# Router gate path: fp32 transposes and fp32 gate matmuls in place of fp16 high/low pairs

A Trainium2 kernel in raw Bass, reviewed for correctness before it was run.

## The reference

~~~python
import numpy as np
import jax
import jax.numpy as jnp
def _softmax(x, axis=-1):
    return jax.nn.softmax(x, axis=axis)
def _gelu(x):
    return jax.nn.gelu(x, approximate=True)
def _silu(x):
    return jax.nn.silu(x)
def _sigmoid(x):
    return jax.nn.sigmoid(x)
def _layernorm(x, axis=-1, eps=1e-05):
    m = jnp.mean(x, axis=axis, keepdims=True)
    v = jnp.var(x, axis=axis, keepdims=True)
    return (x - m) / jnp.sqrt(v + eps)
def _scatter_add(tgt, idx, src, axis=0):
    return tgt.at[idx].add(src)
def _segment_sum(src, seg, n):
    return jax.ops.segment_sum(src, seg, n)
kernel_name = 'mk_macaron_d1_jaxref_r8_ac37a9'
def setup_inputs(seed: int=0):
    np.random.seed(seed)
    _w = jnp.asarray
    def _L0_attn_setup():
        import jax, jax.numpy as jnp
        import numpy as np
        D_MODEL = 128
        NUM_HEADS = 16
        D_K = D_MODEL // NUM_HEADS
        BATCH, SEQ = (2, 256)
        key = jax.random.key(seed)
        k = jax.random.split(key, 5)
        std = np.sqrt(2.0 / (D_MODEL + D_MODEL)).astype(np.float32)
        return {'x': jax.random.normal(k[0], (BATCH, SEQ, D_MODEL), dtype=jnp.float32), 'WQ': jax.random.normal(k[1], (D_MODEL, D_MODEL), dtype=jnp.float32) * std, 'WK': jax.random.normal(k[2], (D_MODEL, D_MODEL), dtype=jnp.float32) * std, 'WV': jax.random.normal(k[3], (D_MODEL, D_MODEL), dtype=jnp.float32) * std, 'WO': jax.random.normal(k[4], (D_MODEL, D_MODEL), dtype=jnp.float32) * std}
    _L0_attn_in = _L0_attn_setup()
    def _L0_ffn_setup():
        import jax, jax.numpy as jnp
        import numpy as np
        B, T, D, H, E, TOPK = (2, 256, 128, 256, 8, 2)
        key = jax.random.key(seed)
        ks = jax.random.split(key, 5)
        s_in = 1.0 / np.sqrt(D)
        s_hid = 1.0 / np.sqrt(H)
        return {'x': jax.random.normal(ks[0], (B, T, D), dtype=jnp.float32), 'gate_w': jax.random.normal(ks[1], (E, D), dtype=jnp.float32) * s_in, 'w1': jax.random.normal(ks[2], (E, H, D), dtype=jnp.float32) * s_in, 'w2': jax.random.normal(ks[3], (E, D, H), dtype=jnp.float32) * s_hid, 'w3': jax.random.normal(ks[4], (E, H, D), dtype=jnp.float32) * s_in}
    _L0_ffn_in = _L0_ffn_setup()
    _d = {'L0_attn_x': _L0_attn_in['x'], 'L0_attn_WQ': _L0_attn_in['WQ'], 'L0_attn_WK': _L0_attn_in['WK'], 'L0_attn_WV': _L0_attn_in['WV'], 'L0_attn_WO': _L0_attn_in['WO'], 'L0_ffn_gate_w': _L0_ffn_in['gate_w'], 'L0_ffn_w1': _L0_ffn_in['w1'], 'L0_ffn_w2': _L0_ffn_in['w2'], 'L0_ffn_w3': _L0_ffn_in['w3']}
    _x0 = _d['L0_attn_x']
    _d['L0_attn_x'] = jax.random.normal(jax.random.fold_in(jax.random.key(seed), 1), (16, 256, 128), dtype=_x0.dtype)
    del _x0
    return _d
def reference(L0_attn_x, L0_attn_WQ, L0_attn_WK, L0_attn_WV, L0_attn_WO, L0_ffn_gate_w, L0_ffn_w1, L0_ffn_w2, L0_ffn_w3):
    def _L0_attn_ref(x, WQ, WK, WV, WO):
        import jax, jax.numpy as jnp
        import numpy as np
        D_MODEL = 128
        NUM_HEADS = 16
        D_K = D_MODEL // NUM_HEADS
        BATCH, SEQ = (2, 256)
        B, S, E = x.shape
        mask = jnp.where(jnp.triu(jnp.ones((S, S), dtype=bool), k=1), -jnp.inf, 0.0).astype(x.dtype)
        def heads(W):
            return (x @ W).reshape(B, S, NUM_HEADS, D_K).transpose(0, 2, 1, 3)
        Q, K, V = (heads(WQ), heads(WK), heads(WV))
        score = jnp.einsum('bhqd,bhkd->bhqk', Q, K) / jnp.sqrt(jnp.asarray(D_K, x.dtype))
        score = score + mask
        score = score - jnp.max(score, axis=-1, keepdims=True)
        score = jnp.exp(score)
        score = score / jnp.sum(score, axis=-1, keepdims=True)
        out = jnp.einsum('bhqk,bhkd->bhqd', score, V)
        out = out.transpose(0, 2, 1, 3).reshape(B, S, E)
        return out @ WO
    def _L0_ffn_ref(x, gate_w, w1, w2, w3):
        import jax, jax.numpy as jnp
        import numpy as np
        B, T, D, H, E, TOPK = (2, 256, 128, 256, 8, 2)
        b, t, d = x.shape
        flat = x.reshape(-1, d)
        probs = jax.nn.softmax(flat @ gate_w.T, axis=-1)
        weights, idx = jax.lax.top_k(probs, TOPK)
        weights = weights / jnp.sum(weights, axis=-1, keepdims=True)
        combine = jnp.sum(jax.nn.one_hot(idx, E, dtype=flat.dtype) * weights[..., None], axis=1)
        h1 = jnp.einsum('nd,ehd->neh', flat, w1)
        h3 = jnp.einsum('nd,ehd->neh', flat, w3)
        y = jnp.einsum('neh,edh->ned', jax.nn.silu(h1) * h3, w2)
        out = jnp.einsum('ned,ne->nd', y, combine)
        return out.reshape(b, t, d)
    x = L0_attn_x
    x = x + 0.5 * _L0_ffn_ref(_layernorm(x, axis=-1), L0_ffn_gate_w, L0_ffn_w1, L0_ffn_w2, L0_ffn_w3)
    x = x + _L0_attn_ref(_layernorm(x, axis=-1), L0_attn_WQ, L0_attn_WK, L0_attn_WV, L0_attn_WO)
    x = x + 0.5 * _L0_ffn_ref(_layernorm(x, axis=-1), L0_ffn_gate_w, L0_ffn_w1, L0_ffn_w2, L0_ffn_w3)
    return x
_drawn_inputs = setup_inputs
def setup_inputs(seed=0):
    import zlib
    import numpy as np
    out = dict(_drawn_inputs(seed))
    spreads = {}
    factors = {}
    for name, (base, spread) in spreads.items():
        noise = np.random.default_rng([zlib.crc32(name.encode()), seed]).standard_normal(out[name].shape)
        drawn = base * np.exp(spread * noise) if base else spread * noise
        out[name] = jnp.asarray(drawn.astype(out[name].dtype))
    for name, factor in factors.items():
        out[name] = (out[name] * factor).astype(out[name].dtype)
    return out
~~~

## The kernel before

This version passed the check below.

Parts that the change does not touch are left out, as marked.

~~~python
from contextlib import ExitStack
import numpy as np
import concourse.bass as bass
from concourse import mybir
F32 = mybir.dt.float32
F16 = mybir.dt.float16
BF16 = mybir.dt.bfloat16
I32 = mybir.dt.int32
ALU = mybir.AluOpType
ACT = mybir.ActivationFunctionType
AX = mybir.AxisListType
P = 128
D = 128
SEQ = 256
HEADS, DK = 16, 8
E, HID = 8, 256
TILES = 4
GTOK = TILES * P
CHUNKS = E * HID // P
LAG = 3
HG = 4
PAIRS = 8
HALF = 64
PARTS = 5
S_COLS = PARTS * HALF
WSCALE = 256.0
EPS = 1e-5
NEG = -1.0e30
MLIMIT = 60000.0
SM_SCALE = DK ** -0.5
SLOTS = 256
GROUPS = 8
ALL = GROUPS * TILES
R0 = (0, 16, 0, 16)
RT = (12, 16, 16, 10)
SETS, SECOND = 4, 2
D0 = (12, 26)
DT = (4, 6)
BLOCKS = tuple(n // 2 for n in DT)
NT = tuple((2 * n * P + E * (SLOTS - 1)) // SLOTS for n in RT)
NTMAX = max(NT)
RTMAX = max(RT)
ETILES = RTMAX * P // SLOTS
Y_TILE = tuple(sum(NT[:s]) for s in range(SETS))
Y_SECOND = Y_TILE[SECOND]
Y_DENSE = (0, E * BLOCKS[0])
U_TILE = tuple(y + E * BLOCKS[0] for y in Y_TILE)
U_SECOND = U_TILE[SECOND]
U_DENSE = (0, E * BLOCKS[0] + sum(NT))
U_END = U_DENSE[1] + E * BLOCKS[1]
T_DENSE = (0, BLOCKS[0])
A_TILE = tuple(sum(RT[:s]) for s in range(SETS))
D_H = 2
D_HID = 4
D_Y = 2
D_IO = 4
D_YG = 4
D_XT = 6
D_YW = 2
D_S = 1
D_ST = 1
D_PT = 4
D_O = 1
# ... lines 64 to 67 left out
def build_macaron(nc, x_in, w_up1, w_up3, w_down, w_small, out, batches):
# ... lines 69 to 71 left out
    sorted_x = [nc.dram_tensor(f"sorted_x{k}", (rows[k], 2 * D), F16, kind="Internal").ap() for k in range(SETS)]
    qk_rows = [nc.dram_tensor(f"qk_rows{k}", (P, 4, GTOK), F16, kind="Internal").ap() for k in range(2)]
    sorted_y = [nc.dram_tensor(f"sorted_y{k}", (rows[k], D), F32, kind="Internal").ap() for k in range(SETS)]
    ctx = ExitStack()
    with ctx:
        def sb(name, shape, dt):
            return ctx.enter_context(nc.sbuf_tensor(name, shape, dt))
        def sem(name):
            return ctx.enter_context(nc.semaphore(name))
        X = sb("X", [P, groups * TILES * D], F32)
        w1h = sb("w1h", [P, E * HID], F16)
        w1l = sb("w1l", [P, E * HID], F16)
        w3h = sb("w3h", [P, E * HID], F16)
        w3l = sb("w3l", [P, E * HID], F16)
        w2h = sb("w2h", [P, CHUNKS * D], F16)
        w2l = sb("w2l", [P, CHUNKS * D], F16)
        NSMALL = 4 * D + E
        wsh = sb("wsh", [P, NSMALL], F16)
        wsl = sb("wsl", [P, NSMALL], F16)
        wsmall_f = sb("wsmall_f", [P, NSMALL], F32)
        ident = sb("ident", [P, P], F32)
        ident_h = sb("ident_h", [P, P], F16)
        ident_b = sb("ident_b", [P, P], BF16)
        causal = sb("causal", [P, 2, P], BF16)
        causal_t = sb("causal_t", [P, 2, P + HALF], BF16)
        rank = sb("rank", [P, ALL, E], F32)
        earlier = sb("earlier", [P, P], BF16)
        ones_b = sb("ones_b", [P, P], BF16)
        zeros = sb("zeros", [P, 2 * D], F16)
        ones_h = sb("ones_h", [P, 2 * D], F16)
        value_row = sb("value_row", [P, 2 * D // 32, 32], F32)
        bounds = sb("bounds", [P, E, ETILES], F32)
        before = sb("before", [P, E, E], F32)
        tile_no = sb("tile_no", [P, NTMAX, E - 1], F32)
        stats = sb("stats", [P, TILES, 6], F32)
        meanvar = sb("meanvar", [P, TILES, 2], F32)
        var_eps = sb("var_eps", [P, TILES], F32)
        minus_half = sb("minus_half", [P, TILES], F32)
        rstd = sb("rstd", [P, TILES], F32)
        xn = sb("xn", [P, TILES, D], F32)
        xh = sb("xh", [P, 2, GTOK], F16)
        xl = sb("xl", [P, 2, GTOK], F16)
        r_stats = sb("r_stats", [P, GROUPS, TILES, 6], F32)
        r_meanvar = sb("r_meanvar", [P, GROUPS, TILES, 2], F32)
        r_var_eps = sb("r_var_eps", [P, GROUPS, TILES], F32)
        r_rstd = sb("r_rstd", [P, GROUPS, TILES], F32)
        r_shift = sb("r_shift", [P, GROUPS, TILES], F32)
        r_xn = sb("r_xn", [P, 2, TILES, D], F32)
        warm = sb("warm", [P, 2], F32)
        xs = sb("xs", [P, ALL, 2 * D], F16)
        xth = sb("xth", [P, 2, 2, GTOK], F16)
        logit = sb("logit", [P, ALL, E], F32)
        masked = sb("masked", [P, ALL, E], F32)
        score = sb("score", [P, ALL, E], F32)
        hot1 = sb("hot1", [P, ALL, E], F32)
        hot2 = sb("hot2", [P, ALL, E], F32)
        comb = sb("comb", [P, max(DT), E], F32)
        top = sb("top", [P, 6, ALL], F32)
        chosen = sb("chosen", [P, RTMAX + 1, E], BF16)
        over = sb("over", [P, E, ETILES], F32)
        ntiles = sb("ntiles", [P, E], F32)
        shares = sb("shares", [P, E, E], F32)
        start = sb("start", [P, E], F32)
        passed = sb("passed", [P, NTMAX, E - 1], F32)
        expert = sb("expert", [P, NTMAX], F32)
        woffset = sb("woffset", [P, SETS, NTMAX + 1], I32)
# ... lines 138 to 158 left out
        taken = [0]
        def part_of(n, shape, dt=F16):
            size = n * int(np.prod(shape)) // (1 if dt is F32 else 2)
            cols = pt_flat[:, taken[0]:taken[0] + size]
# ... lines 163 to 172 left out
        hidl = part_of(D_HID, [2 * SLOTS])
        xd = part_of(2, [2, SLOTS])
        yw = ot[:, :, :, :].rearrange("p a b c -> p (a b c)")[:, 0:D_YW * 2 * D].rearrange("p (n a) -> p n a", n=D_YW)
        xt_first = part_of(D_XT, [2, SLOTS])
        xt_second = qksplit[:, :, :, :].rearrange("p a b c -> p (a b c)")[:, 0:D_XT * 2 * SLOTS]\
            .rearrange("p (n a b) -> p n a b", n=D_XT, a=2)
        bank = ctx.enter_context(nc.psum_tensor("bank", [P, 8, 512], F32))
        B_H1, B_H3, B_T = 0, 2, 5
        B_Y = 4, 7
        B_S, B_ST, B_O = 0, 2, 5
        B_M0, B_M1 = 6, 7
        t_bank = bank[:, B_T, 0:SLOTS].bitcast(F16)
        def y_half(n):
            return bank[:, B_Y[(n - (U_SECOND if n >= U_SECOND else 0)) % 2], 0:2 * D]
        def rt_bank(g):
            return bank[:, B_H1 + g % 2, :].bitcast(F16)
        def rg_bank(g):
            return bank[:, B_H3 + g % 2, 0:TILES * E]
        x_loaded = [sem(f"x_loaded{g}") for g in range(GROUPS)]
        small_loaded = sem("small_loaded")
        w_loaded = [sem(f"w_loaded{k}") for k in range(12)]
        w_hi = sem("w_hi")
        w_lo = sem("w_lo")
        consts = sem("consts")
        ln_stats = sem("ln_stats")
        ln_mean = sem("ln_mean")
        eps_added = sem("eps_added")
        rstd_done = sem("rstd_done")
        xn_done = sem("xn_done")
        m0_ready = sem("m0_ready")
        m0_hi = sem("m0_hi")
# ... lines 204 to 265 left out
        def hold(eng, what, value):
            eng.wait_ge(what, value)
            eng.sem_inc(held, 1)
        def no_use(eng, use, count):
            if count is m1_freed:
                eng.wait_ge(m1_freed, use)
                eng.wait_ge(m1_ready, use + 1)
            eng.sem_inc(count, 1)
        CONSTS = 22
        block = ctx.enter_context(nc.Block())
        M0_ATT = 2
        FIRST = 10
        ROUTED = FIRST
        assert batches == FIRST + 6
        def m0_route(g):
            return M0_ATT + (6 * g + 15 if g < 4 else (40, 43, 45, 48)[g - 4])
        M0_SUMS = 0, 1, M0_ATT + 37, M0_ATT + 47
# ... lines 283 to 303 left out
        EARLY = 2 * TILES
        ADD_STEPS = RT[1] // 2
        GATHERS = ([(0, t, k) for t in range(RT[0]) for k in range(2)],
# ... lines 307 to 318 left out
        AHEAD = 4
# ... lines 320 to 331 left out
        def _(sp):
            xv = x_in.rearrange("(t p) d -> p t d", p=P)
            Xv = X[:, :].rearrange("p (t d) -> p t d", d=D)
            for g in range(groups):
                sp.dma_start(Xv[:, g * TILES:(g + 1) * TILES, :], xv[:, g * TILES:(g + 1) * TILES, :])\
                    .then_inc(x_loaded[g], 16)
                if g == 0:
                    sp.dma_start(wsmall_f[:, :], w_small).then_inc(small_loaded, 16)
            def fill(k):
                sp.dma_start(sorted_x[k].rearrange("(t p) d -> p t d", p=P),
# ... lines 342 to 458 left out
        def _(pool):
# ... lines 460 to 466 left out
            pool.wait_ge(consts, 4)
            ps.tensor_copy(ident_h[:, :], ident[:, :]).then_inc(consts, 1)
            ps.tensor_copy(ident_b[:, :], ident[:, :]).then_inc(consts, 1)
            def routing_constants():
                ps.iota(rank[:, :, :], pattern=[[0, ALL], [-1, E]], base=E, channel_multiplier=0,
                        allow_small_or_imprecise_dtypes=True).then_inc(consts, 1)
                ps.memset(ones_b[:, :], 1.0).then_inc(consts, 1)
                ps.memset(earlier[:, :], 1.0).then_inc(consts, 1)
                ps.memset(chosen[:, RTMAX, :], 0.0).then_inc(consts, 1)
                ps.memset(before[:, :, :], 1.0).then_inc(consts, 1)
                ps.iota(bounds[:, :, :], pattern=[[0, E], [SLOTS, ETILES]], base=0, channel_multiplier=0,
                        allow_small_or_imprecise_dtypes=True).then_inc(consts, 1)
                ps.iota(tile_no[:, :, :], pattern=[[1, NTMAX], [0, E - 1]], base=0, channel_multiplier=0,
                        allow_small_or_imprecise_dtypes=True).then_inc(consts, 1)
                pool.wait_ge(consts, 13)
                ps.affine_select(out=earlier[:, :], in_=earlier[:, :], compare_op=ALU.is_ge, fill=0.0,
# ... lines 483 to 498 left out
            def layer_norm(n):
# ... lines 500 to 502 left out
                ps.tensor_tensor(rstd[:, :], var_eps[:, :], minus_half[:, :], ALU.pow).then_inc(rstd_done, 1)
            def route_norm(s, g, buf):
                n = GROUPS * s + g
                hold(pool, r_mean, TILES * (n + 1))
# ... lines 507 to 519 left out
            FREE = 12
# ... lines 521 to 527 left out
            def scatter(s, t, pace=None, ks=range(2)):
                if t == 0 and 0 in ks:
                    pool.wait_ge(rows_done, s + 1)
                    pool.wait_ge(xs_lo, GROUPS * (s // SECOND) + -(-(R0[s] + RT[s]) // TILES))
                    pool.wait_ge(zeroed[s], 16)
                for k in ks:
                    if pace is not None:
                        pace(2 * t + k)
                    ps.indirect_dma_start(
                        out=sorted_x[s],
                        out_offset=bass.IndirectOffsetOnAxis(ap=row[:, s, k, t:t + 1], axis=0),
                        in_=xs[:, R0[s] + t, :], in_offset=None).then_inc(scattered[s], 16)
            def gather(s, t, ks=range(2)):
                if t == 0 and 0 in ks:
# ... lines 542 to 564 left out
            def clamp(b, q):
                part = negmax[:, q % 2].rearrange("p h a s -> p s (h a)")
                hold(pool, m_combined, 3 * (b + 1))
                ps.tensor_scalar(negmax_h[:, q % 2], part[:, 0:PARTS + 1:PARTS, :],
                                 -MLIMIT, MLIMIT, ALU.max, ALU.min).then_inc(clamp_done, 1)
            def step(b, q, G, scores=True, ln=True, gathers=(), route=None, scatters=(None, ())):
                first, moments = scatters
                for slot in range(PAIRS):
# ... lines 573 to 598 left out
                scatter(3, d // 2, ks=[d % 2])
            for d, (s, t, k) in enumerate(GATHERS[1]):
                pool.wait_ge(y_ready, done(gather_unit(1, d), D_HID))
                gather(s, t, [k])
        @block.scalar
        def _(act):
            s_ = nc.scalar
            act.sem_inc(silu_done, D_H)
            act.sem_inc(hi_done, D_H)
            act.sem_inc(y_copied, D_Y)
            for q in range(D_IO):
                act.sem_inc(y_stored[q], 16)
            act.sem_inc(exp_done, D_ST)
            act.sem_inc(o_copied, D_O)
            act.wait_ge(small_loaded, 16)
            s_.activation(wsh[:, :], wsmall_f[:, :], ACT.Copy, scale=WSCALE).then_inc(w_hi, 1)
            def x_high(use, par):
                act.wait_ge(m0_ready, done(use))
                s_.activation(xh[:, par, :], bank[:, B_M0, :], ACT.Copy).then_inc(m0_hi, 1)
            def normalise_first(g):
                act.wait_ge(r_scaled, g + 1)
                if g >= 2:
                    act.wait_ge(xs_lo, g - 1)
                for t in range(TILES):
                    s_.activation(r_xn[:, g % 2, t, :], X[:, (TILES * g + t) * D:(TILES * g + t + 1) * D], ACT.Identity,
                                  bias=r_shift[:, g, t:t + 1], scale=r_rstd[:, g, t:t + 1])\
                        .then_inc(r_xn_first, 1)
            def rows_high(s, g):
                if s == 0:
                    act.wait_ge(r_xn_first, TILES * (g + 1))
                else:
                    act.wait_ge(r_xn_done, TILES * (g + 1))
                s_.activation(xs[:, bass.ds(TILES * g, TILES), 0:D], r_xn[:, g % 2], ACT.Copy)\
                    .then_inc(xs_hi, 1)
            def transposed_first(g):
                act.wait_ge(rt_ready, g + 1)
                if g >= 2:
                    act.wait_ge(rg_ready, g - 1)
                s_.activation(xth[:, g % 2].rearrange("p a b -> p (a b)"), rt_bank(g), ACT.Copy)\
                    .then_inc(rt_copied, 1)
            def transposed(g):
                act.wait_ge(m0_ready, done(m0_route(g)))
                s_.activation(xth[:, 0].rearrange("p a b -> p (a b)"), bank[:, B_M0, :].bitcast(F16),
                              ACT.Copy).then_inc(m0_freed, 1)
            def tanh(n, t0, count):
                act.wait_ge(gate_diff, n + 1)
                s_.activation(top[:, 5, t0:t0 + count], top[:, 4, t0:t0 + count], ACT.Tanh, scale=0.5 / WSCALE)\
                    .then_inc(gate_tanh, 1)
            def block_copy(p, m):
                k = T_DENSE[p] + m
                act.wait_ge(t_ready, done(k))
                if k >= 2:
                    act.wait_ge(h3_ready, done(block_end(k - 2)))
                s_.activation(xd[:, k % 2].rearrange("p a b -> p (a b)"), t_bank, ACT.Copy)\
                    .then_inc(t_copied, 1)
            def hidden(n):
                act.wait_ge(h1_ready, done(n))
                act.wait_ge(prod_done, freed(n))
                s_.activation(silu[:, n % D_H], bank[:, B_H1 + n % 2, :], ACT.Silu, scale=1.0 / WSCALE)\
                    .then_inc(silu_done, 1)
            def hidden_high(n):
                act.wait_ge(prod_done, done(n, D_H))
                act.wait_ge(y_ready, freed(n))
                s_.activation(hidh[:, n % D_HID], prod[:, n % D_H], ACT.Copy).then_inc(hi_done, 1)
            def y_copy(s, i):
                y, uses = y_place(s, i)
# ... lines 665 to 674 left out
            def y_weigh(p, m, e):
# ... lines 676 to 679 left out
                for u in range(2):
                    s_.activation(yw[:, k % D_YW, u * D:(u + 1) * D], y_half(n)[:, u * D:(u + 1) * D],
                                  ACT.Copy, scale=comb[:, 2 * m + u, e:e + 1]).then_inc(y_weighted, 1)
            def experts(s, end, beside=None):
                for i in range(NT[s]):
# ... lines 685 to 700 left out
            def weight_high(k):
                for n, w in enumerate((w1h, w3h, w2h)):
                    act.wait_ge(w_loaded[3 * k + n], 16)
                    s_.activation(w[:, k * 512:(k + 1) * 512], wstage[:, 3 * k + n, :], ACT.Copy,
                                  scale=WSCALE).then_inc(w_hi, 1)
            for g in range(GROUPS):
                normalise_first(g)
# ... lines 708 to 722 left out
            def q_high(G, par):
                act.wait_ge(m0_ready, done(m0_use(G, 1)))
                s_.activation(qksplit[:, par, 1, :], bank[:, B_M0, :], ACT.Copy, scale=1.0 / WSCALE)\
                    .then_inc(m0_hi, 1)
            def k_high(G, par):
                act.wait_ge(m0_ready, done(m0_use(G, 2)))
                s_.activation(qksplit[:, par, 2, :], bank[:, B_M0, :], ACT.Copy, scale=1.0 / WSCALE)\
                    .then_inc(m0_hi, 1)
            def v_copy(G, par):
                act.wait_ge(m0_ready, done(m0_use(G, 3)))
                s_.activation(vaug[:, par, :, :, 0:DK],
                             bank[:, B_M0, :].rearrange("p (t h d) -> p t h d", t=TILES, d=DK),
                             ACT.Copy, scale=1.0 / WSCALE).then_inc(m0_freed, 1)
            def o_copy(b, q, half):
                act.wait_ge(pv_done, done(4 * b + 2 * half + 1, D_PT))
                s_.activation(ot[:, q % 2, 2 * half:2 * half + 2, :].rearrange("p a b -> p (a b)"),
                             bank[:, B_O, :], ACT.Copy).then_inc(o_copied, 1)
            def max_copy(b, q, use):
                act.wait_ge(m1_ready, done(use))
                if not isinstance(b, int) or b > 1:
                    act.wait_ge(m_placed, 32 * (b - 1))
                s_.activation(negmax_t[0:HEADS, q % 2, :], bank[0:HEADS, B_M1, 0:SEQ], ACT.Copy).then_inc(m1_freed, 1)
            def o_high(use):
                act.wait_ge(m1_ready, done(use))
                s_.activation(oh[:, :], bank[:, B_M1, 0:SEQ], ACT.Copy).then_inc(oh_done, 1)
            def step(b, q, G, prev=True, route=None):
                for u in range(PAIRS):
                    hg = u // 2
# ... lines 751 to 753 left out
                    s_.activation(pt[:, hg, (u % 2) * 768:(u % 2 + 1) * 768].rearrange("p (a n) -> p a n", a=2),
                                  bank[:, B_ST:B_ST + 2, 0:384], ACT.Exp, scale=SM_SCALE).then_inc(exp_done, 1)
                    if u == 0 and prev:
                        o_copy(b - 1, q - 1, 1)
# ... lines 758 to 815 left out
            for i in range(LAG):
                ahead(U_SECOND + i, U_SECOND, U_END)
                if i == 0:
                    o_high(M1_TAIL + 2)
            experts(2, U_END, last_group)
            experts(3, U_END)
            dense(1, U_END)
        @block.vector
        def _(dve):
            v_ = nc.vector
            dve.sem_inc(prod_done, D_H)
            dve.sem_inc(lo_done, D_H)
            dve.sem_inc(y_added, D_Y)
            dve.sem_inc(s_reduced, D_S)
            dve.wait_ge(w_hi, 1)
            v_.scalar_tensor_tensor(wsl[:, :], wsmall_f[:, :], WSCALE, wsh[:, :], ALU.mult, ALU.subtract)\
                .then_inc(w_lo, 1)
            def x_tile(t, n=1):
                return X[:, bass.ds(t * D, n * D)]
            def ln_stat(n, t, tile):
                v_.bn_stats(stats[:, t, :], x_tile(tile)).then_inc(ln_stats, 1)
            def ln_mean_of(n, t):
                hold(dve, ln_stats, TILES * n + t + 1)
                v_.bn_aggr(meanvar[:, t, :], stats[:, t, :]).then_inc(ln_mean, 1)
            def normalise(n, t, tile):
                if t == 0:
                    dve.wait_ge(rstd_done, done(n))
                v_.tensor_scalar(xn[:, t, :], x_tile(tile), meanvar[:, t, 0:1], rstd[:, t:t + 1],
                                 ALU.subtract, ALU.mult).then_inc(xn_done, 1)
            def x_low(n_hi, use, par):
                dve.wait_ge(m0_hi, done(n_hi))
                v_.tensor_tensor(xl[:, par, :], bank[:, B_M0, :], xh[:, par, :], ALU.subtract)\
                    .then_inc(m0_freed, 1)
            def hi_use(g):
                return 3 * g
            def row_stats(g, buf, tiles):
                for t in tiles:
                    v_.bn_stats(r_stats[:, buf, t, :], x_tile(TILES * g + t)).then_inc(r_stated, 1)
            def row_means(s, g, buf):
                for t in range(TILES):
                    hold(dve, r_stated, TILES * (GROUPS * s + g) + t + 1)
                    v_.bn_aggr(r_meanvar[:, buf, t, :], r_stats[:, buf, t, :]).then_inc(r_mean, 1)
            def normalise_rows(g, buf, tiles=range(TILES)):
                dve.wait_ge(r_rstd_done, done(GROUPS + g))
                dve.wait_ge(xs_lo, GROUPS + g)
                for t in tiles:
                    v_.tensor_scalar(r_xn[:, g % 2, t, :], x_tile(TILES * g + t),
                                     r_meanvar[:, buf, t, 0:1], r_rstd[:, buf, t:t + 1], ALU.subtract, ALU.mult)\
                        .then_inc(r_xn_done, 1)
            def rows_low(s, g):
                dve.wait_ge(xs_hi, GROUPS * s + g + 1)
                sl = bass.ds(TILES * g, TILES)
                v_.tensor_tensor(xs[:, sl, D:2 * D], r_xn[:, g % 2], xs[:, sl, 0:D],
                                 ALU.subtract).then_inc(xs_lo, 1)
            def logits_first(g):
                dve.wait_ge(rg_ready, g + 1)
                v_.tensor_copy(logit[:, TILES * g:TILES * (g + 1), :],
                               rg_bank(g).rearrange("p (a b) -> p a b", b=E)).then_inc(rg_copied, 1)
            def logits(g):
                dve.wait_ge(m0_ready, done(m0_route(g) + 1))
                v_.tensor_copy(logit[:, bass.ds(TILES * g, TILES), :],
                               bank[:, B_M0, 0:TILES * E].rearrange("p (a b) -> p a b", b=E))\
                    .then_inc(m0_freed, 1)
            def statistics(s, g, buf):
                row_stats(g, buf, range(TILES))
                row_means(s, g, buf)
# ... lines 882 to 884 left out
            def link(ins):
                ins.then_inc(gate_step, 1)
                links[0] += 1
                dve.wait_ge(gate_step, links[0])
            def first(src, peak, which, hot, t0, n):
                ts = slice(t0, t0 + n)
                link(v_.tensor_reduce(top[:, peak, ts], src[:, ts, :], AX.X, ALU.max))
# ... lines 892 to 894 left out
                link(v_.tensor_tensor(hot[:, ts, :], score[:, ts, :], bc(top[:, which, ts], n), ALU.is_equal))
            def highest(t0, n):
                first(logit, 0, 1, hot1, t0, n)
            def second(t0, n, s=None):
                ts = slice(t0, t0 + n)
                link(v_.scalar_tensor_tensor(masked[:, ts, :], hot1[:, ts, :], NEG, logit[:, ts, :],
# ... lines 901 to 908 left out
            def places(s):
                n = RT[s]
                dve.wait_ge(m0_ready, done(M0_SUMS[s]))
                total = bank[:, B_M0, n * E:(n + 1) * E]
                link(v_.tensor_tensor(over[:, :, :], total.unsqueeze(2).broadcast_to([P, E, ETILES]),
# ... lines 914 to 918 left out
                v_.scalar_tensor_tensor(place[:, 0:n, :],
                                        start[:, :].unsqueeze(1).broadcast_to([P, n, E]), float(SLOTS),
                                        bank[:, B_M0, 0:n * E].rearrange("p (a b) -> p a b", b=E),
                                        ALU.mult, ALU.add).then_inc(m0_freed, 1)
            def rows_of_tokens(s):
                n = RT[s]
                dve.wait_ge(m0_freed, M0_SUMS[s] + 1)
                for k, hot in enumerate((hot1, hot2)):
                    link(v_.tensor_tensor(score[:, 0:n, :], hot[:, R0[s]:R0[s] + n, :], place[:, 0:n, :], ALU.mult))
                    link(v_.tensor_reduce(rowf[:, k, 0:n], score[:, 0:n, :], AX.X, ALU.add))
                v_.tensor_scalar(row[:, s, :, 0:n], rowf[:, :, 0:n], 1.0, None, ALU.mult).then_inc(rows_done, 1)
            def tile_experts(s):
                n = NT[s]
# ... lines 932 to 935 left out
                v_.tensor_scalar(woffset[:, s, 0:n], expert[:, 0:n], float(HID), None, ALU.mult)\
                    .then_inc(tiles_done, 1)
            def weights(use, p, t0, n):
                ts = slice(t0, t0 + n)
                dve.wait_ge(gate_tanh, use + 1)
# ... lines 941 to 957 left out
            def product(n):
# ... lines 959 to 962 left out
                v_.scalar_tensor_tensor(prod[:, n % D_H], bank[:, B_H3 + n % 2, :], 1.0 / WSCALE,
                                        silu[:, n % D_H], ALU.mult, ALU.mult).then_inc(prod_done, 1)
            def add(s, t):
                a = A_TILE[s] + t
                buf, tile = a % D_YG, R0[s] + t
                dve.wait_ge(gathered[buf], 32 * (a // D_YG + 1))
                for k in range(2):
                    v_.scalar_tensor_tensor(x_tile(tile), yg[:, buf, k, :],
                                            weight[:, s // SECOND, k, tile:tile + 1],
                                            x_tile(tile), ALU.mult, ALU.add).then_inc(x_sum, 1)
                    dve.wait_ge(x_sum, 2 * a + k + 1)
            def weighted_add(p, m, e):
# ... lines 975 to 1091 left out
            def step(b, q, G, prev=True, adds=(), route=None, buf=None):
                odd = q % 2 == 1
                for k in range(PAIRS):
# ... lines 1095 to 1125 left out
                    if b == ROUTED:
                        if k == 2:
                            dve.wait_ge(m0_freed, m0_route(3) + 2)
                            highest(R0[2], RT[2])
                        if k == 5:
# ... lines 1131 to 1201 left out
            for b in range(batches):
                step(b, b % 4, b // 2, prev=b > 0, adds=add_units(b) if b < ADD_STEPS else (),
                     route=b // 2 - 1 if b % 2 and b > 1 else None, buf=b // 2 % 2)
            dve.wait_ge(m0_freed, m0_route(GROUPS - 2) + 2)
            highest(R0[3], RT[3])
            o_norm(batches, M1_TAIL, 0)
# ... lines 1208 to 1218 left out
            def last_group(unit):
# ... lines 1220 to 1232 left out
                if slot == 10:
                    dve.wait_ge(m0_freed, m0_route(GROUPS - 1) + 2)
                    highest(D0[1], DT[1])
                if slot == 11:
# ... lines 1237 to 1245 left out
        def _(pe):
            t_ = nc.tensor
            pe.sem_inc(y_ready, D_HID)
            pe.sem_inc(pv_done, D_PT)
            def x_transpose(n, use):
                pe.wait_ge(xn_done, TILES * (n + 1))
                if not isinstance(use, int) or use > 0:
                    pe.wait_ge(m0_freed, use)
                for t in range(TILES):
                    last = t_.transpose(bank[:, B_M0, t * P:(t + 1) * P], xn[:, t, :], ident[:, :])
                last.then_inc(m0_ready, 1)
            def split_product(dst, ah, al, bh, bl):
                t_.matmul(dst, ah, bh, start=True, stop=False)
                t_.matmul(dst, ah, bl, start=False, stop=False)
                return t_.matmul(dst, al, bh, start=False, stop=True)
            def transposes(dst, g, halves=range(2)):
                for h in halves:
                    for t in range(TILES):
                        c0 = h * GTOK + t * P
                        last = t_.transpose(dst[:, c0:c0 + P],
                                            xs[:, bass.ds(TILES * g + t, 1), h * D:(h + 1) * D]
                                            .rearrange("p a b -> p (a b)"), ident_h[:, :])
                return last
            def gates(into, buf):
                gate = slice(4 * D, 4 * D + E)
                for t in range(TILES):
                    xh_, xl_ = xth[:, buf, 0, t * P:(t + 1) * P], xth[:, buf, 1, t * P:(t + 1) * P]
                    dst = into[:, t * E:(t + 1) * E]
                    t_.matmul(dst, xh_, wsh[:, gate], start=True, stop=False)
                    t_.matmul(dst, xh_, wsl[:, gate], start=False, stop=False)
                    t_.matmul(dst, xl_, wsh[:, gate], start=False, stop=False)
                    last = t_.matmul(dst, xl_, wsl[:, gate], start=False, stop=True)
                return last
            def transpose_first(g):
                pe.wait_ge(xs_lo, g + 1)
                if g >= 2:
                    pe.wait_ge(rt_copied, g - 1)
                transposes(rt_bank(g), g).then_inc(rt_ready, 1)
            def gate_first(g):
                pe.wait_ge(rt_copied, g + 1)
                if g >= 2:
                    pe.wait_ge(rg_copied, g - 1)
                gates(rg_bank(g), g % 2).then_inc(rg_ready, 1)
            def transpose_rows(g, halves=range(2)):
                if 0 in halves:
                    pe.wait_ge(xs_hi, GROUPS + g + 1)
                    pe.wait_ge(m0_freed, m0_route(g))
                if 1 in halves:
                    pe.wait_ge(xs_lo, GROUPS + g + 1)
                last = transposes(bank[:, B_M0, :].bitcast(F16), g, halves)
                if 1 in halves:
                    last.then_inc(m0_ready, 1)
            def gate(g):
                pe.wait_ge(m0_freed, m0_route(g) + 1)
                gates(bank[:, B_M0, :], 0).then_inc(m0_ready, 1)
            def sums(s):
                n = RT[s]
                pe.wait_ge(hot_done, s + 1)
                if s > 0:
                    pe.wait_ge(m0_freed, M0_SUMS[s])
                dst = bank[:, B_M0, 0:(n + 1) * E]
                t_.matmul(dst, earlier[:, :], chosen[:, RTMAX - n:, :], start=True, stop=False,
                          skip_group_check=True)
                for t in range(n):
                    last = t_.matmul(dst[:, (t + 1) * E:], ones_b[:, :],
                                     chosen[:, RTMAX - n + t, :].unsqueeze(1).broadcast_to([P, n - t, E]),
                                     start=False, stop=t == n - 1, skip_group_check=True)
                last.then_inc(m0_ready, 1)
            def block_parts(p, m):
                if T_DENSE[p] + m > 0:
# ... lines 1316 to 1323 left out
            COLUMNS, PIECE = 40, 4
            column_regs = [pe.alloc_register(f"weight_column{k}") for k in range(COLUMNS)]
            columns = [[] for _ in range(SETS)]
            def weight_columns(s, count=None):
                i0 = len(columns[s])
                i1 = min(NT[s], i0 + (count or NT[s]))
# ... lines 1330 to 1444 left out
            WQ, WK, WV, WO = (slice(k * D, (k + 1) * D) for k in range(4))
            def project(G, par, which):
                use = m0_use(G, 1 + which)
                pe.wait_ge(m0_freed, use)
                if which < 2:
                    w = (WQ, WK)[which]
                    last = split_product(bank[:, B_M0, :], wsh[:, w], wsl[:, w], xh[:, par, :], xl[:, par, :])
                else:
                    for t in range(TILES):
                        toks = slice(t * P, (t + 1) * P)
                        last = split_product(bank[:, B_M0, toks], xh[:, par, toks], xl[:, par, toks],
                                             wsh[:, WV], wsl[:, WV])
                last.then_inc(m0_ready, 1)
            def side(a):
                return slice(HALF * a, HALF * (a + 1))
            def score_quarter(g, n):
                return ((0, 0), (3, HALF))[n] if g == 0 else ((1, 0), (2, 2 * HALF))[n]
            def score_products(b, q, u, G_z=None, b0=B_S, spare=0):
# ... lines 1463 to 1467 left out
                for n in range(2):
                    for a in range(2):
                        rows = slice(HALF * a, HALF * (a + 1) - 1)
                        for g in range(2):
# ... lines 1472 to 1474 left out
                            t_.matmul(bank[side(g), b0 + a, c0:c0 + keys], zc[rows, par, 0, u, q0:q0 + HALF],
                                      zc[rows, par, 1, u, e * SEQ:e * SEQ + keys],
                                      start=n == 0, stop=False, skip_group_check=True)
            def causal_ends(dst):
                return dst.rearrange("p (s k) -> p s k", k=P)[:, 0:3:2, :]
            def one(a):
# ... lines 1481 to 1554 left out
            def step(b, q, G, prev=True, route=None):
                par = (q // 2 + 1) % 2
                for u in range(PAIRS):
# ... lines 1558 to 1568 left out
                        sums(2)
                    if q % 2 == 0 and u == 3 and G_ok(G + 1):
                        project(G + 1, par, 2)
                    if u in (1, 3) and prev:
                        o_back(b, q, m1_use(b), u // 2)
                    if u == 4:
                        if b_ok(b + 1):
                            max_transpose(b + 1, q + 1, max_use(b))
                        else:
                            pe.wait_ge(m1_freed, max_use(b))
                            no_use(pe, max_use(b), m1_ready)
                    if u == 5 and prev:
                        o_transpose(m1_use(b) + 3)
                    if q % 2 == 0 and u == 5 and G_ok(G + 2):
                        x_transpose(G + 2, m0_use(G + 2))
                    if u in (5, 6) and route is not None:
                        transpose_rows(route, [u - 5])
                    if u in (2, 4, 6):
                        values(b, q, u // 2 - 1)
                    if u == 7:
                        if route is not None:
                            gate(route)
                        if prev:
                            o_project(m1_use(b) + 4)
                        else:
                            for use in (max_use(b) + 1, max_use(b) + 2):
                                pe.wait_ge(m1_freed, use)
                                no_use(pe, use, m1_ready)
                    if b == ROUTED + 2:
                        weight_columns(2, PIECE)
            def second_columns(slot):
                if slot >= NT[0] - 8:
# ... lines 1601 to 1646 left out
_INS = ("x_in", "w_up1", "w_up3", "w_down", "w_small")
def kernel(L0_attn_x, L0_attn_WQ, L0_attn_WK, L0_attn_WV, L0_attn_WO, L0_ffn_gate_w, L0_ffn_w1,
# ... lines 1649 to 1661 left out
    args = [nc.dram_tensor(n, arrays[n].shape, F32, kind="ExternalInput").ap() for n in _INS]
    out = nc.dram_tensor("out", (batches * SEQ, D), F32, kind="ExternalOutput").ap()
# ... lines 1664 to 1667 left out
~~~

## The change

The router logits no longer go through fp16 high and low halves. TensorE transposes the normalised rows `r_xn` directly in fp32, ScalarE copies the transpose to `xt_rows`, and one fp32 matmul per token tile against the gate columns of `wsmall_f` replaces four fp16 matmuls. `wsh` and `wsl` lose their gate columns, and the tanh scale drops `WSCALE` because the gate weights are now unscaled. TensorE does half as many transposes and a quarter as many gate matmul instructions, and it no longer waits for the split `xs`.

~~~diff
--- before.py
+++ after.py
@@ -85,10 +85,10 @@
         w3l = sb("w3l", [P, E * HID], F16)
         w2h = sb("w2h", [P, CHUNKS * D], F16)
         w2l = sb("w2l", [P, CHUNKS * D], F16)
         NSMALL = 4 * D + E
-        wsh = sb("wsh", [P, NSMALL], F16)
-        wsl = sb("wsl", [P, NSMALL], F16)
+        wsh = sb("wsh", [P, 4 * D], F16)
+        wsl = sb("wsl", [P, 4 * D], F16)
         wsmall_f = sb("wsmall_f", [P, NSMALL], F32)
         ident = sb("ident", [P, P], F32)
         ident_h = sb("ident_h", [P, P], F16)
         ident_b = sb("ident_b", [P, P], BF16)
@@ -118,9 +118,9 @@
         r_shift = sb("r_shift", [P, GROUPS, TILES], F32)
         r_xn = sb("r_xn", [P, 2, TILES, D], F32)
         warm = sb("warm", [P, 2], F32)
         xs = sb("xs", [P, ALL, 2 * D], F16)
-        xth = sb("xth", [P, 2, 2, GTOK], F16)
+        xt_rows = sb("xt_rows", [P, 2, GTOK], F32)
         logit = sb("logit", [P, ALL, E], F32)
         masked = sb("masked", [P, ALL, E], F32)
         score = sb("score", [P, ALL, E], F32)
         hot1 = sb("hot1", [P, ALL, E], F32)
@@ -184,9 +184,9 @@
         t_bank = bank[:, B_T, 0:SLOTS].bitcast(F16)
         def y_half(n):
             return bank[:, B_Y[(n - (U_SECOND if n >= U_SECOND else 0)) % 2], 0:2 * D]
         def rt_bank(g):
-            return bank[:, B_H1 + g % 2, :].bitcast(F16)
+            return bank[:, B_H1 + g % 2, :]
         def rg_bank(g):
             return bank[:, B_H3 + g % 2, 0:TILES * E]
         x_loaded = [sem(f"x_loaded{g}") for g in range(GROUPS)]
         small_loaded = sem("small_loaded")
@@ -610,16 +610,17 @@
                 act.sem_inc(y_stored[q], 16)
             act.sem_inc(exp_done, D_ST)
             act.sem_inc(o_copied, D_O)
             act.wait_ge(small_loaded, 16)
-            s_.activation(wsh[:, :], wsmall_f[:, :], ACT.Copy, scale=WSCALE).then_inc(w_hi, 1)
+            s_.activation(wsh[:, :], wsmall_f[:, 0:4 * D], ACT.Copy, scale=WSCALE).then_inc(w_hi, 1)
             def x_high(use, par):
                 act.wait_ge(m0_ready, done(use))
                 s_.activation(xh[:, par, :], bank[:, B_M0, :], ACT.Copy).then_inc(m0_hi, 1)
             def normalise_first(g):
                 act.wait_ge(r_scaled, g + 1)
                 if g >= 2:
                     act.wait_ge(xs_lo, g - 1)
+                    act.wait_ge(rt_ready, g - 1)
                 for t in range(TILES):
                     s_.activation(r_xn[:, g % 2, t, :], X[:, (TILES * g + t) * D:(TILES * g + t + 1) * D], ACT.Identity,
                                   bias=r_shift[:, g, t:t + 1], scale=r_rstd[:, g, t:t + 1])\
                         .then_inc(r_xn_first, 1)
@@ -633,17 +634,15 @@
             def transposed_first(g):
                 act.wait_ge(rt_ready, g + 1)
                 if g >= 2:
                     act.wait_ge(rg_ready, g - 1)
-                s_.activation(xth[:, g % 2].rearrange("p a b -> p (a b)"), rt_bank(g), ACT.Copy)\
-                    .then_inc(rt_copied, 1)
+                s_.activation(xt_rows[:, g % 2], rt_bank(g), ACT.Copy).then_inc(rt_copied, 1)
             def transposed(g):
                 act.wait_ge(m0_ready, done(m0_route(g)))
-                s_.activation(xth[:, 0].rearrange("p a b -> p (a b)"), bank[:, B_M0, :].bitcast(F16),
-                              ACT.Copy).then_inc(m0_freed, 1)
+                s_.activation(xt_rows[:, 0], bank[:, B_M0, :], ACT.Copy).then_inc(m0_freed, 1)
             def tanh(n, t0, count):
                 act.wait_ge(gate_diff, n + 1)
-                s_.activation(top[:, 5, t0:t0 + count], top[:, 4, t0:t0 + count], ACT.Tanh, scale=0.5 / WSCALE)\
+                s_.activation(top[:, 5, t0:t0 + count], top[:, 4, t0:t0 + count], ACT.Tanh, scale=0.5)\
                     .then_inc(gate_tanh, 1)
             def block_copy(p, m):
                 k = T_DENSE[p] + m
                 act.wait_ge(t_ready, done(k))
@@ -827,9 +826,9 @@
             dve.sem_inc(lo_done, D_H)
             dve.sem_inc(y_added, D_Y)
             dve.sem_inc(s_reduced, D_S)
             dve.wait_ge(w_hi, 1)
-            v_.scalar_tensor_tensor(wsl[:, :], wsmall_f[:, :], WSCALE, wsh[:, :], ALU.mult, ALU.subtract)\
+            v_.scalar_tensor_tensor(wsl[:, :], wsmall_f[:, 0:4 * D], WSCALE, wsh[:, :], ALU.mult, ALU.subtract)\
                 .then_inc(w_lo, 1)
             def x_tile(t, n=1):
                 return X[:, bass.ds(t * D, n * D)]
             def ln_stat(n, t, tile):
@@ -1257,45 +1256,32 @@
             def split_product(dst, ah, al, bh, bl):
                 t_.matmul(dst, ah, bh, start=True, stop=False)
                 t_.matmul(dst, ah, bl, start=False, stop=False)
                 return t_.matmul(dst, al, bh, start=False, stop=True)
-            def transposes(dst, g, halves=range(2)):
-                for h in halves:
-                    for t in range(TILES):
-                        c0 = h * GTOK + t * P
-                        last = t_.transpose(dst[:, c0:c0 + P],
-                                            xs[:, bass.ds(TILES * g + t, 1), h * D:(h + 1) * D]
-                                            .rearrange("p a b -> p (a b)"), ident_h[:, :])
+            def transposes(dst, g):
+                for t in range(TILES):
+                    last = t_.transpose(dst[:, t * P:(t + 1) * P], r_xn[:, g % 2, t, :], ident[:, :])
                 return last
             def gates(into, buf):
                 gate = slice(4 * D, 4 * D + E)
                 for t in range(TILES):
-                    xh_, xl_ = xth[:, buf, 0, t * P:(t + 1) * P], xth[:, buf, 1, t * P:(t + 1) * P]
-                    dst = into[:, t * E:(t + 1) * E]
-                    t_.matmul(dst, xh_, wsh[:, gate], start=True, stop=False)
-                    t_.matmul(dst, xh_, wsl[:, gate], start=False, stop=False)
-                    t_.matmul(dst, xl_, wsh[:, gate], start=False, stop=False)
-                    last = t_.matmul(dst, xl_, wsl[:, gate], start=False, stop=True)
+                    last = t_.matmul(into[:, t * E:(t + 1) * E], xt_rows[:, buf, t * P:(t + 1) * P], wsmall_f[:, gate],
+                                     start=True, stop=True)
                 return last
             def transpose_first(g):
-                pe.wait_ge(xs_lo, g + 1)
+                pe.wait_ge(r_xn_first, TILES * (g + 1))
                 if g >= 2:
                     pe.wait_ge(rt_copied, g - 1)
                 transposes(rt_bank(g), g).then_inc(rt_ready, 1)
             def gate_first(g):
                 pe.wait_ge(rt_copied, g + 1)
                 if g >= 2:
                     pe.wait_ge(rg_copied, g - 1)
                 gates(rg_bank(g), g % 2).then_inc(rg_ready, 1)
-            def transpose_rows(g, halves=range(2)):
-                if 0 in halves:
-                    pe.wait_ge(xs_hi, GROUPS + g + 1)
-                    pe.wait_ge(m0_freed, m0_route(g))
-                if 1 in halves:
-                    pe.wait_ge(xs_lo, GROUPS + g + 1)
-                last = transposes(bank[:, B_M0, :].bitcast(F16), g, halves)
-                if 1 in halves:
-                    last.then_inc(m0_ready, 1)
+            def transpose_rows(g):
+                pe.wait_ge(r_xn_done, TILES * (g + 1))
+                pe.wait_ge(m0_freed, m0_route(g))
+                transposes(bank[:, B_M0, :], g).then_inc(m0_ready, 1)
             def gate(g):
                 pe.wait_ge(m0_freed, m0_route(g) + 1)
                 gates(bank[:, B_M0, :], 0).then_inc(m0_ready, 1)
             def sums(s):
@@ -1580,10 +1566,10 @@
                     if u == 5 and prev:
                         o_transpose(m1_use(b) + 3)
                     if q % 2 == 0 and u == 5 and G_ok(G + 2):
                         x_transpose(G + 2, m0_use(G + 2))
-                    if u in (5, 6) and route is not None:
-                        transpose_rows(route, [u - 5])
+                    if u == 5 and route is not None:
+                        transpose_rows(route)
                     if u in (2, 4, 6):
                         values(b, q, u // 2 - 1)
                     if u == 7:
                         if route is not None:
~~~

## The check

The check is the build for the chip, then a run in the instruction-level simulator with its race detector on. The run must end, and the outputs must be finite and agree with the reference within bounds. The ways it can end:

A. it passes
B. a data race: two accesses to the same memory (SBUF, PSUM or DRAM) that nothing orders, a PSUM bank conflict among them
C. a semaphore race: a wait that different increments can meet, or an increment or clear that is not ordered with a wait and can change what the wait sees
D. deadlock or hang: instructions wait on each other for ever, whether the build finds the cycle, the simulator stops, or the run times out
E. NaN or inf turns up in an output or on the way
F. wrong values: finite, but they differ from the reference by more than the check allows
G. a read of memory that was never written or still holds another tile's data, or an access out of bounds
H. the build refuses the kernel: no space, an operand or instruction that the hardware rules do not allow, or a check of the builder such as low-precision accumulation
I. the chip stops the program with an error

## The review, before the run

The main risk is `r_xn`, which has gained a third reader. It has two buffers, and TensorE now reads them as well as ScalarE (`rows_high`) and VectorE (`rows_low`).

**`r_xn`, first pass.**
- ScalarE writes buffer g%2 in `normalise_first(g)`, and the last reader there is group g-2.
- The new `act.wait_ge(rt_ready, g - 1)` is met by the last transpose of group g-2, so the count is exact. `xs_lo` ≥ g-1 still covers the other two readers.
- The read after the write is covered by `pe.wait_ge(r_xn_first, TILES * (g + 1))`, at four increments per group.

**Deadlock through that wait.** TensorE's `transpose_first(g-2)` needs `r_xn_first` from an earlier ScalarE trip and `rt_copied` ≥ g-3. The ScalarE loop body is partly left out. If `transposed_first` trails `normalise_first` by one or two groups, everything needed precedes the wait. A trail of three, with gates one group behind transposes, would be needed to close a cycle.

**`r_xn`, second pass.**
- VectorE writes in `normalise_rows(g)`, which has no new wait for TensorE.
- Group g-2 was transposed four steps earlier. `logits(g-2)` on VectorE waits `m0_ready` for `m0_route(g-2)+1`, which follows those transposes on TensorE.
- `route=b // 2 - 1` on odd steps keeps that order.
- For g=0 and 1, the prior readers are first-pass groups 6 and 7. `logits_first` waits `rg_ready` 7 and 8, after their transposes.

**TensorE no longer waits on `xs_lo`.** This deserves the least trust. The dense blocks still appear to transpose `xs` on TensorE, and the body of `block_parts` is not shown.
- Pass one needs tiles 12–15, group 3. TensorE's wait for `r_xn_first` 32 follows `normalise_first(7)`, which waited `xs_lo` ≥ 6, so `rows_low(0,3)` is ordered.
- Pass two needs tiles 26–31. Group 6 is covered because `scatter(3)` waits `xs_lo` ≥ 15 and experts(3) consume its rows.
- Group 7's `rows_low` should precede slot 10 of `last_group` on VectorE. Later VectorE results that TensorE must consume come before dense(1), which runs last.

**`xt_rows`.**
- It is 2·512·4 = 4096 bytes, the same as `xth`.
- `transposed_first(g)` waits `rg_ready` ≥ g-1 before overwriting.
- In pass two, buffer 0 is rewritten only after `m0_ready` of the next route, which follows `gate(g)`.

**`wsmall_f` on TensorE.** ScalarE waits `small_loaded` before its first activation, and TensorE's gate waits on a ScalarE increment (`rt_copied` or `m0_freed`). VectorE already reads this buffer through the same kind of chain (`w_hi`).

**`ident`.** `ident_h` was copied from it after `consts` 4, so any wait that was good for `ident_h` covers it.

**Bank uses.**
- Four 128-column fp32 transposes fill exactly one 512-word bank, as `x_transpose` already does.
- `transpose_rows` still makes one `m0_ready` increment. It now comes at u=5 instead of u=6, with the same `m0_freed` wait and `gate` still at u=7.
- Routes are on odd steps, so the u=5 `x_transpose` on even steps does not meet them.
- The wait on `r_xn_done` is weaker than the old `xs_hi` wait, so it adds no cycle.

**PSUM accumulation.** Each gate output is a complete group with `start=True, stop=True` on its own eight columns. Clearing bits for the next group loses nothing, which agrees with the Trainium skill, "PSUM — Partial Sum Buffer".

**Shapes.** `wsh` and `wsl` have 512 columns. `WO` ends at 4·D = 512, and both producers slice `wsmall_f[:, 0:4 * D]`. The transpose and gate operands are all fp32.

**Numerics.** Gate weights are unscaled, so logits shrink by 256. The tanh scale changes from 0.5/256 to 0.5, which is consistent. Maxima, equality tests and the `NEG` mask do not depend on the scale. fp32 products are at least as close as the four-term split, so top-2 choices should hold.

Chances: A 0.85, B 0.05, C 0.01, D 0.03, E 0.005, F 0.025, G 0.01, H 0.015, I 0.005.
Forecast: A.

## The result

The version passed the check. It also gave the right result on a Trainium2 chip.

## Why

The change moves TensorE from `xs` to `r_xn` and from `xth` to `xt_rows`. The shown orderings below fit the pass. No run with any of them removed is shown.

**`r_xn`, first pass.** ScalarE writes buffer g%2 in `normalise_first(g)`, and TensorE transposes group g-2 from that buffer. The added line `act.wait_ge(rt_ready, g - 1)` is met by exactly g-1 increments, those of groups 0 to g-2. Each comes from the last of four transposes. The Trainium skill page "TensorE: Matmul & The Clock Gate" says matmuls complete in program order, so the last one covers the other three. The old `xs_lo` wait covers the ScalarE and VectorE readers only. A threshold of g-2 would have stopped counting the group that matters, unless a left-out trip order covers it. Not run.

**That wait closes no cycle on the shown lines.** In ScalarE's loop, `normalise_first(g)` opens trip g. For g of 4 or more, the holder, `transpose_first(g-2)` on TensorE, itself waits for `rt_copied` of g-3. Those increments come from `transposed_first` of groups 0 to g-4. They are ahead of `normalise_first(g)` in ScalarE's order if that copy trails by at most three groups. TensorE's gates add needs of their own, and both orders are partly left out. The finished run shows that no cycle exists.

**`r_xn`, second pass.** VectorE now writes the buffer, and `normalise_rows` has gained no wait. Route g runs at step 2g+3 for g up to 6, so group g-2 was handled four steps earlier. `logits(g-2)` on VectorE waits for `m0_ready` at `m0_route(g) + 1` for its own group, and TensorE increments that after the transposes. For groups 0 and 1 the earlier readers are first-pass groups 6 and 7. `logits_first` waits for `rg_ready` of 7 and 8, after their transposes. The exact places of these calls in VectorE's stream are left out.

**`xt_rows`.** In the first pass, `act.wait_ge(rg_ready, g - 1)` holds the copy until the gates of group g-2 are done. In the second pass only buffer 0 is used. The wait in `transposed(g)` counts increments that follow `gate(g-1)` in TensorE's order.

**Counts on bank `B_M0`.** `transpose_rows` made one `m0_ready` increment over two calls and now makes one in a single call. The uses in `m0_route` therefore keep their numbers. Incrementing after each half, or calling twice, would have let later waits on `m0_ready` be met too early. Not run. Four 128-column fp32 transposes fill 512 words, the same 2 KiB that 1024 fp16 values took.

**Scale.** The gate weights come from `wsmall_f` without `WSCALE`, so the logits shrink by 256. The tanh scale goes from `0.5 / WSCALE` to `0.5`. Had the old scale stayed, the tanh would be close to zero and the two chosen experts would get almost equal weights: finite and wrong. Not run. Maxima and `is_equal` do not depend on the scale, and `NEG` still dwarfs any logit.

**Sizes.** `wsh` and `wsl` shrink to 512 columns. The remaining slices end at 4·D = 512, and the gate slice 512:520 now reads `wsmall_f`, which keeps all 520.

**Not settled.** TensorE no longer waits for `xs_lo` in these functions. Whether other TensorE reads of `xs` relied on that wait depends on left-out bodies. The race detector reported nothing, which supports their being ordered some other way but does not show by which line.

## On a chip

The check counts a PSUM bank conflict that nothing orders as a data race, and none was reported; the Trainium skill page "PSUM — Partial Sum Buffer" says that on silicon such a conflict raises an error without any arbitration. A simulator pass leaves open whether fp32 gate products on silicon round closely enough to keep every top-2 choice; nothing shown speaks to that in advance. The chip run reported here gave the right result, which fits both, for these inputs only.

## The review in hindsight

The forecast of A was right. What decided it was taking TensorE as a third reader of `r_xn` and closing each reuse: "The new `act.wait_ge(rt_ready, g - 1)` is met by the last transpose of group g-2, so the count is exact." The scale step, that logits shrink by 256 and the tanh scale follows, closed the question of scale. Naming the dropped `xs_lo` wait as the least trusted place was fair, since that ordering was only implied.

One step is loose. The review says "A trail of three, with gates one group behind transposes, would be needed to close a cycle." If TensorE issues the transposes of a group and then the gates of the group before, `transpose_first(g-2)` is preceded only by gates up to group g-4. Those need `transposed_first(g-4)`, which a trail of three has already issued before `normalise_first(g)`. With a trail of three, a cycle closes if the gates of group g-3 come ahead of the transposes of group g-2. The `rt_copied` counts in `transpose_first` and `gate_first` show this. The conclusion did not depend on it.

## What to carry to other kernels

When a change lets an engine read a buffer one stage earlier than before, list every writer of that buffer in every pass and find the line that holds each writer back until the new reader is done. When it also drops a wait, ask what else that wait was ordering. When a scale leaves an operand, follow it to every constant that undid it. When several calls merge into one, check that the semaphore still gets the same number of increments.
